# A change to a kernel

A Trainium2 kernel in Tile for eight cores. Each change is traced through the code before it is run; then its result is given, and at the end why.

## The kernel

This version passes the check below.

~~~python
from concourse import mybir
import concourse.bass as bass
from concourse.masks import make_identity
from concourse.replica_groups import get_cc_xor_peer_info
BF = mybir.dt.bfloat16
F32 = mybir.dt.float32
I32 = mybir.dt.int32
ALU = mybir.AluOpType
AF = mybir.ActivationFunctionType
POOL = mybir.EngineType.Pool
PE, SP = mybir.EngineType.PE, mybir.EngineType.SP
EPS = 1e-5
SCALE = 96.0 ** -0.5
ALL = [list(range(8))]
ARMS = 256
def input_shard_spec():
    return {
        "x": (("core_a", "core_b"), "hbm", None),
        "ctx_4096": (("core_a", "core_b"), None, None),
    }
def route(arm, xor):
    p = get_cc_xor_peer_info(arm.logical, xor, node_id_4=arm.node_id_4)
    return dict(pid=p.peer_pid, routing_id=p.peer_routing_id, dma_engine_mask=p.peer_dma_mask)
def kernel(tc, ins, outs):
    nc = tc.nc
    x, ctx = ins["x"], ins["ctx_4096"]
    Wq, Wk, Wv, Wo = (ins["L0_xattn_" + n] for n in ("Wq", "Wk", "Wv", "Wo"))
    gate_w, up_w, down_w, fc1_w, fc2_w, exp_w, gamma, beta = (
        ins["L0_ffn_" + n]
        for n in ("gate_w", "up_w", "down_w", "fc1_w", "fc2_w", "expert_w", "ln_gamma", "ln_beta")
    )
    out = outs[0]
    with (
        tc.sbuf_pool(name="w", bufs=1) as wp,
        tc.sbuf_pool(name="a", bufs=1) as ap,
        tc.sbuf_pool(name="t", bufs=2) as tp,
        tc.psum_pool(name="psb", bufs=2) as psb,
        tc.psum_pool(name="pss", bufs=4) as pss,
        tc.manual_schedule(engines={PE, SP}),
    ):
        wsrc = wp.tile([128, 512], BF, name="wsrc")
        nc.vector.memset(wsrc[:], 0.0)
        eps = wp.tile([128, 1], F32, name="eps")
        nc.vector.memset(eps[:], EPS)
        warm = pss.tile([128, 512], F32, name="sm")
        for _ in range(11):
            nc.tensor.matmul(warm[:], lhsT=wsrc[:, :128], rhs=wsrc[:], start=True, stop=True)
        wdst = wp.tile([128, 1], F32, name="wdst")
        nc.scalar.activation(wdst[:], eps[:], AF.Sqrt)
        xo = ap.tile([128, 2, 1024], BF, name="xo")
        for t in range(2):
            nc.sync.dma_start(out=xo[:, t, :], in_=x[0, t * 128 : t * 128 + 128, :])
        hT = ap.tile([128, 8, 320], BF, name="hT")
        nc.sync.dma_start_transpose(out=hT[:, :, 256:320], in_=ctx[0])
        def load_T(w, rows, name, tag=None, width=None, cuts=()):
            n = w.shape[1] // 128
            full = wp.tile([128, width or n * rows], BF, name=name, tag=tag or name)
            t = full[:, : n * rows].rearrange("p (k r) -> p k r", r=rows)
            wfull[name] = full
            for a, b in zip((0,) + cuts, cuts + (rows,)):
                nc.sync.dma_start_transpose(out=t[:, :, a:b], in_=w[a:b, :])
                marks.append(t[0:1, 0, b - 1 : b])
            return t
        def load_N(w, name, pieces=1, tag=None):
            n = w.shape[0] // 128
            t = wp.tile([128, n, w.shape[1]], BF, name=name, tag=tag or name)
            for i in range(pieces):
                a, b = i * n // pieces, (i + 1) * n // pieces
                nc.sync.dma_start(out=t[:, a:b, :], in_=w[a * 128 : b * 128, :].rearrange("(k p) n -> p k n", p=128))
            return t
        wfull, marks = {}, []
        WkT = load_T(Wk, 384, "WkT")
        WvT = load_T(Wv, 384, "WvT")
        WqT = load_T(Wq, 1536, "WqT", tag="bigA", width=16384, cuts=(384, 768))
        ident = wp.tile([128, 128], BF, name="ident")
        make_identity(nc, ident[:])
        ones = wp.tile([128, 128], BF, name="ones")
        nc.gpsimd.memset(ones[:], 1.0)
        V = nc.vector
        def rsqrt(var, r):
            nc.scalar.activation(r, var, AF.Sqrt, bias=eps[:, 0:1])
            V.reciprocal(r, r)
        def ln_stats(srcs):
            st = tp.tile([128, len(srcs), 6], F32, name="st")
            for i, s in enumerate(srcs):
                V.bn_stats(out=st[:, i, :], in_=s)
            mv = tp.tile([128, 2], F32, name="mv")
            V.bn_aggr(out=mv[:], in_=st[:].rearrange("p a b -> p (a b)"))
            r = tp.tile([128, 1], F32, name="r")
            rsqrt(mv[:, 1:2], r[:])
            return mv, r
        cnt = [0]
        def evac(o, i):
            cnt[0] += 1
            (nc.vector.tensor_copy if cnt[0] % 2 else nc.scalar.copy)(o, i)
        def ln(src):
            mv, r = ln_stats([src[:, :512], src[:, 512:]])
            xn = tp.tile([128, 1024], BF, name="xn")
            V.tensor_scalar(
                out=xn[:], in0=src, scalar1=mv[:, 0:1], scalar2=r[:, 0:1], op0=ALU.subtract, op1=ALU.mult
            )
            return xn
        def tr(xn, dst, cp=evac):
            for g in range(2):
                pt = pss.tile([128, 4, 128], BF, name="sm")
                for j in range(4):
                    nc.tensor.transpose(pt[:, j, :], xn[:, (4 * g + j) * 128 : (4 * g + j + 1) * 128], ident[:])
                cp(dst[:, 4 * g : 4 * g + 4, :], pt[:])
        for t in range(2):
            tr(ln(xo[:, t, :]), hT[:, :, t * 128 : (t + 1) * 128])
        PIECES = [(0, 0, 96, 0, 0), (0, 96, 32, 1, 0), (1, 0, 32, 1, 32), (1, 32, 32, 1, 64), (1, 64, 64, 2, 0),
                  (2, 0, 32, 2, 64), (2, 32, 32, 3, 0), (2, 64, 32, 3, 32), (2, 96, 32, 3, 64)]
        def proj96(WT, base, dst, n, w, dve):
            ps = pss.tile([128, 512], F32, name="sm")
            for k in range(8):
                nc.tensor.matmul(
                    ps[:, :n],
                    lhsT=WT[:, k, base + 128 * w : base + 128 * w + 128],
                    rhs=hT[:, k, 0:n],
                    start=(k == 0),
                    stop=(k == 7),
                )
            for tl, p0, c, h, d0 in PIECES:
                if tl == w:
                    (nc.vector.tensor_copy if h in dve else nc.scalar.copy)(dst[d0 : d0 + c, h, 0:n], ps[p0 : p0 + c, :n])
        kT = ap.tile([96, 4, 320], BF, name="kT")
        kO = ap.tile([96, 4, 320], BF, name="kO")
        vT = ap.tile([128, 2, 4, 97], BF, name="vT")
        vO = ap.tile([128, 2, 4, 97], BF, name="vO")
        vC = ap.tile([128, 4, 97], BF, name="vC")
        for w in range(3):
            proj96(WkT, 0, kT, 320, w, (0, 2))
        nc.gpsimd.memset(vT[:, :, :, 96:97], 1.0)
        nc.gpsimd.memset(vC[:], 0.0)
        for g in range(4):
            lo = 64 * (g % 2)
            nc.gpsimd.memset(vC[lo : lo + 64, g, 96:97], 1.0)
        for t in range(2):
            ps = pss.tile([128, 512], F32, name="sm")
            for k in range(8):
                nc.tensor.matmul(
                    ps[:, :384], lhsT=hT[:, k, t * 128 : (t + 1) * 128], rhs=WvT[:, k, :], start=(k == 0), stop=(k == 7)
                )
            evac(vT[:, t, :, 0:96], ps[:, :384].rearrange("p (h d) -> p h d", d=96))
        ps = pss.tile([128, 512], F32, name="sm")
        for k in range(8):
            for j in range(2):
                nc.tensor.matmul(
                    ps[64 * j : 64 * j + 64, :384],
                    lhsT=hT[:, k, 256:320],
                    rhs=WvT[:, k, :],
                    start=(k == 0),
                    stop=(k == 7),
                )
        for j in range(2):
            evac(
                vC[64 * j : 64 * j + 64, j::2, 0:96],
                ps[64 * j : 64 * j + 64, :384].rearrange("p (h d) -> p h d", d=96)[:, j::2, :],
            )
        for m in marks:
            nc.gpsimd.tensor_copy(kO[0:1, 0, 0:1], m[0:1])
        with tc.collective(replica_groups=ALL, shared_outs=[kO[:], vO[:]], sems=2, alternate_barrier_sems=True) as cc:
            for arm in tc.SwitchCoreId([POOL], n=ARMS):
                r = route(arm, 1)
                n = r["dma_engine_mask"].bit_count()
                cc.remote_dma(kO[:], kT[:], remote_sem=cc.sems[0], **r)
                cc.remote_dma(vO[:], vT[:], remote_sem=cc.sems[1], **r)
                cc.wait_inc(cc.sems[0], n, acquire=[kO[:]])
                cc.wait_inc(cc.sems[1], n, acquire=[vO[:]])
        wfull["WoT"] = wp.tile([128, 16384], BF, name="WoT", tag="bigB")
        WoT = wfull["WoT"][:, :12288].rearrange("p (k r) -> p k r", r=1024)
        nc.gpsimd.tensor_copy(WoT[0:1, 0, 0:1], kO[0:1, 0, 0:1])
        nc.gpsimd.tensor_copy(WoT[0:1, 0, 0:1], vO[0:1, 0, 0, 0:1])
        for a in (0, 512):
            nc.sync.dma_start_transpose(out=WoT[:, :, a : a + 512], in_=Wo[a : a + 512, :])
        nc.gpsimd.memset(wfull["WoT"][:, 12288:16384], 0.0)
        up = wp.tile([128, 8, 2048], BF, name="up")
        fc1 = wp.tile([128, 8, 512], BF, name="fc1")
        nc.sync.dma_start(out=fc1[:], in_=fc1_w[:, :].rearrange("(k p) n -> p k n", p=128))
        gw = load_N(gate_w, "gw")
        for i in range(2):
            nc.sync.dma_start(
                out=up[:, 4 * i : 4 * i + 4, :], in_=up_w[512 * i : 512 * i + 512, :].rearrange("(k p) n -> p k n", p=128)
            )
        ex = load_N(exp_w, "ex")
        fc2 = load_N(fc2_w, "fc2")
        gb = wp.tile([128, 2, 1024], BF, name="gb", tag="WvT")
        gam, bet = gb[:, 0, :], gb[:, 1, :]
        gs = {f: ap.tile([128, 1024 // f], BF, name="gs%d" % f) for f in (2, 4)}
        nc.sync.dma_start(out=gam, in_=gamma[:].unsqueeze(0).to_broadcast([128, 1024]))
        nc.sync.dma_start(out=bet, in_=beta[:].unsqueeze(0).to_broadcast([128, 1024]))
        for f, g in gs.items():
            n, w = 128 // f, 1024 // f
            for j in range(f):
                nc.sync.dma_start(
                    out=g[n * j : n * j + n, :], in_=gamma[w * j : w * j + w].unsqueeze(0).to_broadcast([n, w])
                )
        dn = load_N(down_w, "dn", 2, tag="bigA")
        qT = ap.tile([128, 16, 256], BF, name="qT")[0:96]
        oT = ap.tile([128, 12, 256], BF, name="oT")
        P, PT, OB = {}, {}, {}
        def Q(g, w):
            proj96(WqT, 384 * g, qT[:, 4 * g : 4 * g + 4, :], 256, w, ((0, 2), (0, 1, 2), range(4), range(4))[g])
        def S(g, t):
            if t % 2 == 0:
                P[g, t // 2] = tp.tile([128, 2, 1024], BF, name="P", bufs=6)
            src = kT if t < 2 else kO
            ps = psb.tile([128, 2, 512], F32, name="big")
            for j in range(2):
                nc.tensor.matmul(
                    ps[:, j, :],
                    lhsT=src[:, g, (t % 2) * 128 : (t % 2) * 128 + 128],
                    rhs=qT[:, 4 * g + 2 * j : 4 * g + 2 * j + 2, :],
                    start=True,
                    stop=True,
                )
            nc.scalar.activation(P[g, t // 2][:, t % 2, :], ps[:].rearrange("p a b -> p (a b)"), AF.Exp, scale=SCALE)
        def T(g0):
            pt = PT[g0] = PT[g0 + 1] = tp.tile([128, 1024], BF, name="pt")
            ps = psb.tile([128, 2, 512], F32, name="big")
            for j in range(2):
                for g in range(2):
                    nc.tensor.matmul(
                        ps[64 * g : 64 * g + 64, j, :],
                        lhsT=kT[:, g0 + g, 256:320],
                        rhs=qT[:, 4 * (g0 + g) + 2 * j : 4 * (g0 + g) + 2 * j + 2, :],
                        start=True,
                        stop=True,
                    )
            nc.scalar.activation(pt[:], ps[:].rearrange("p a b -> p (a b)"), AF.Exp, scale=SCALE)
        def AV(g, q):
            ps = pss.tile([128, 512], F32, name="sm")
            for h in range(4):
                c0 = h * 256 + q * 128
                o = ps[:, h * 97 : h * 97 + 97]
                for t in range(4):
                    vv = (vT if t < 2 else vO)[:, t % 2, g, :]
                    nc.tensor.matmul(
                        o, lhsT=P[g, t // 2][:, t % 2, c0 : c0 + 128], rhs=vv, start=(t == 0), stop=False
                    )
                nc.tensor.matmul(o, lhsT=PT[g][:, c0 : c0 + 128], rhs=vC[:, g, :], start=False, stop=True)
            pv = ps[:, 0:388].rearrange("p (h d) -> p h d", d=97)
            rc = tp.tile([128, 4, 1], F32, name="rc")
            nc.vector.reciprocal(rc[:], pv[:, :, 96:97])
            ob = OB[g, q] = tp.tile([128, 384], BF, name="ob", bufs=3)
            nc.vector.tensor_tensor(
                out=ob[:].rearrange("p (h d) -> p h d", d=96),
                in0=pv[:, :, 0:96],
                in1=rc[:].to_broadcast([128, 4, 96]),
                op=ALU.mult,
            )
        def OT(g, q):
            pt2 = pss.tile([128, 3, 128], BF, name="sm")
            for j in range(3):
                nc.tensor.transpose(pt2[:, j, :], OB[g, q][:, 128 * j : 128 * j + 128], ident[:])
            V.tensor_copy(oT[:, 3 * g : 3 * g + 3, q * 128 : q * 128 + 128], pt2[:])
        Q(0, 0), Q(0, 1), Q(0, 2)
        Q(1, 0), Q(1, 1), S(0, 0), Q(1, 2), S(0, 1)
        Q(2, 0), T(0), Q(2, 1), S(0, 2), Q(2, 2), S(0, 3)
        S(1, 0), S(1, 1), AV(0, 0), S(1, 2), AV(0, 1), OT(0, 0), S(1, 3), OT(0, 1)
        S(2, 0), Q(3, 0), S(2, 1), Q(3, 1), S(2, 2), Q(3, 2), S(2, 3), AV(1, 0), T(2), AV(1, 1)
        S(3, 0), OT(1, 0), S(3, 1), AV(2, 0), S(3, 2), OT(1, 1), S(3, 3), AV(2, 1), OT(2, 0), AV(3, 0), OT(2, 1), AV(3, 1)
        x1 = [tp.tile([128, 1024], F32, name="x1", tag="P", bufs=6) for _ in range(2)]
        nT = ap.tile([128, 8, 256], BF, name="nT", tag="hT")
        rwb = ap.tile([128, 256], F32, name="rwb")
        xn2 = [None, None]
        def wo(q, ps, n, cs):
            for c in cs:
                nc.tensor.matmul(
                    ps,
                    lhsT=oT[:, c, q * 128 : q * 128 + 128],
                    rhs=WoT[:, c, n * 512 : n * 512 + 512],
                    start=(c == 0),
                    stop=(c == 11),
                )
        st2 = [tp.tile([128, 2, 6], F32, name="st2") for _ in range(2)]
        def add_x(q, ps, n):
            cs = slice(n * 512, n * 512 + 512)
            V.tensor_tensor(out=x1[q][:, cs], in0=ps, in1=xo[:, q, cs], op=ALU.add)
            V.bn_stats(out=st2[q][:, n, :], in_=x1[q][:, cs])
        def ln2(q):
            mv = tp.tile([128, 2], F32, name="mv")
            V.bn_aggr(out=mv[:], in_=st2[q][:].rearrange("p a b -> p (a b)"))
            r = tp.tile([128, 1], F32, name="r")
            rsqrt(mv[:, 1:2], r[:])
            xn2[q] = tp.tile([128, 1024], BF, name="xn")
            V.tensor_scalar(
                out=xn2[q][:], in0=x1[q][:], scalar1=mv[:, 0:1], scalar2=r[:, 0:1], op0=ALU.subtract, op1=ALU.mult
            )
        def bank():
            return psb.tile([128, 2, 512], F32, name="big")[:, 0, :]
        pw = [bank(), bank()]
        wo(0, pw[0], 0, range(9))
        wo(0, pw[1], 1, range(3))
        OT(3, 0)
        wo(0, pw[1], 1, range(3, 6))
        wo(0, pw[0], 0, range(9, 12))
        add_x(0, pw[0], 0)
        OT(3, 1)
        wo(0, pw[1], 1, range(6, 12))
        add_x(0, pw[1], 1)
        ln2(0)
        pw = [bank(), bank()]
        for c in range(0, 8, 4):
            for n in range(2):
                wo(1, pw[n], n, range(c, c + 4))
        tr(xn2[0], nT[:, :, 0:128])
        for n in range(2):
            wo(1, pw[n], n, range(8, 12))
        for n in range(2):
            add_x(1, pw[n], n)
        ln2(1)
        ev = wfull["WoT"]
        GROUPS = [(0, 1), (128, 2), (192, 4), (224, 4)]
        sizes = [8192 // f for _, f in GROUPS]
        evs = [
            ev[:, sum(sizes[:i]) : sum(sizes[: i + 1])].rearrange("p (s c) -> p s c", s=8) for i in range(4)
        ]
        xe = wp.tile([128, 2, 4, 256], BF, name="xe", tag="WkT")
        xl, eo = xe[:, 0], xe[:, 1]
        xbc = ap.tile([128, 2048], BF, name="xbc", tag="qT")
        res = [xbc[:, sum(sizes[:i]) // 8 : sum(sizes[: i + 1]) // 8] for i in range(4)]
        pms = {}
        for f in (2, 4):
            n = 128 // f
            pms[f] = ap.tile([128, 128], F32, name="pm%d" % f)
            for i in range(f):
                for j in range(f):
                    nc.gpsimd.tensor_scalar(
                        out=pms[f][n * i : n * i + n, n * j : n * j + n],
                        in0=ident[n * i : n * i + n, n * i : n * i + n],
                        scalar1=1.0 / f,
                        scalar2=None,
                        op0=ALU.mult,
                    )
        def residual(i):
            r0, f = GROUPS[i]
            n, w, t, p = 128 // f, 1024 // f, r0 // 128, r0 % 128
            for j in range(f):
                nc.gpsimd.tensor_tensor(
                    out=res[i][n * j : n * j + n, :],
                    in0=x1[t][p : p + n, w * j : w * j + w],
                    in1=bet[p : p + n, w * j : w * j + w],
                    op=ALU.add,
                )
        def gate(q):
            rows = slice(q * 128, q * 128 + 128)
            ps = pss.tile([128, 512], F32, name="sm")
            for k in range(8):
                nc.tensor.matmul(ps[:, :8], lhsT=nT[:, k, rows], rhs=gw[:, k, :], start=(k == 0), stop=(k == 7))
            m8 = tp.tile([128, 8], F32, name="m8")
            V.max(out=m8[:], in_=ps[:, :8])
            rw = tp.tile([128, 1], F32, name="rw")
            V.tensor_tensor(out=rw[:], in0=m8[:, 0:1], in1=m8[:, 1:2], op=ALU.add)
            dg = tp.tile([128, 2, 128], BF, name="dg")
            V.tensor_scalar(out=dg[:, 0, :], in0=ident[:], scalar1=rw[:, 0:1], scalar2=None, op0=ALU.mult)
            V.scalar_tensor_tensor(
                out=dg[:, 1, :], in0=ident[:], scalar=rw[:, 0:1], in1=dg[:, 0, :], op0=ALU.mult, op1=ALU.subtract
            )
            return dg
        def lat1(q):
            rows = slice(q * 128, q * 128 + 128)
            ps = pss.tile([128, 4, 128], F32, name="sm")
            for m in range(4):
                for k in range(8):
                    nc.tensor.matmul(
                        ps[:, m, :],
                        lhsT=fc1[:, k, m * 128 : m * 128 + 128],
                        rhs=nT[:, k, rows],
                        start=(k == 0),
                        stop=(k == 7),
                    )
            nc.scalar.copy(xl[:, :, rows], ps[:])
        def lat2(q, dg):
            rows = slice(q * 128, q * 128 + 128)
            ps2 = pss.tile([128, 512], F32, name="sm")
            for j in range(2):
                nc.tensor.matmul(ps2[:, :128], lhsT=ones[:], rhs=dg[:, j, :], start=(j == 0), stop=(j == 1))
            nc.scalar.copy(rwb[:, rows], ps2[:, :128])
            ps = pss.tile([128, 4, 128], F32, name="sm")
            for m in range(4):
                for k in range(4):
                    nc.tensor.matmul(
                        ps[:, m, :],
                        lhsT=ex[:, k, m * 128 : m * 128 + 128],
                        rhs=xl[:, k, rows],
                        start=(k == 0),
                        stop=(k == 3),
                    )
            V.tensor_tensor(
                out=eo[:, :, rows],
                in0=ps[:],
                in1=rwb[:, rows].unsqueeze(1).to_broadcast([128, 4, 128]),
                op=ALU.mult,
            )
        def upj(q, h, i4):
            rows = slice(q * 128, q * 128 + 128)
            ps = pss.tile([128, 4, 128], F32, name="sm")
            for i in range(4):
                for k in range(8):
                    nc.tensor.matmul(
                        ps[:, i, :],
                        lhsT=up[:, k, (4 * i4 + i) * 128 : (4 * i4 + i + 1) * 128],
                        rhs=nT[:, k, rows],
                        start=(k == 0),
                        stop=(k == 7),
                    )
            r = tp.tile([128, 4, 128], BF, name="relu")
            nc.scalar.activation(r[:], ps[:], AF.Relu)
            V.tensor_tensor(out=h[:, 4 * i4 : 4 * i4 + 4, :], in0=r[:], in1=r[:], op=ALU.mult)
        def out_rows(i):
            r0, f = GROUPS[i]
            n, w, t, p = 128 // f, 1024 // f, r0 // 128, r0 % 128
            halves = 2 if f == 1 else 1
            w2 = 512 if f == 1 else w
            st = tp.tile([128, 2, 6], F32, name="st")
            pp = []
            for b in range(halves):
                ps = pss.tile([128, 512], F32, name="sm")
                for m in range(20):
                    l, wt = (eo[:, m, r0 : r0 + n], fc2[:, m, :]) if m < 4 else (h[t][:, m - 4, p : p + n], dn[:, m - 4, :])
                    for j in range(f):
                        nc.tensor.matmul(
                            ps[n * j : n * j + n, :w2],
                            lhsT=l,
                            rhs=wt[:, (b + j) * w2 : (b + j + 1) * w2],
                            start=(m == 0),
                            stop=(m == 19),
                            **({"tile_position": (0, n * j)} if f == 4 else {}),
                        )
                V.bn_stats(out=st[:, b, :], in_=ps[:, :w2])
                pp.append(ps)
            return st, pp, w2
        def finish(i, st, pp, w2):
            f = GROUPS[i][1]
            mv = tp.tile([128, 3], F32, name="mv3")
            V.bn_aggr(out=mv[:, 0:2], in_=st[:, 0 : len(pp), :].rearrange("p a b -> p (a b)"))
            var, mean, gm = mv[:, 1:2], mv[:, 0:1], gam
            if f > 1:
                gm = gs[f]
                V.scalar_tensor_tensor(out=var, in0=mean, scalar=mean, in1=var, op0=ALU.mult, op1=ALU.add)
                V.tensor_scalar(out=mv[:, 2:3], in0=mean, scalar1=-1.0, scalar2=None, op0=ALU.mult)
                pc = pss.tile([128, 512], F32, name="sm")
                nc.tensor.matmul(pc[:, 0:3], lhsT=pms[f][:], rhs=mv[:], start=True, stop=True)
                d = tp.tile([128, 4], F32, name="d")
                V.tensor_copy(d[:, 0:3], pc[:, 0:3])
                V.scalar_tensor_tensor(
                    out=d[:, 3:4], in0=d[:, 0:1], scalar=d[:, 2:3], in1=d[:, 1:2], op0=ALU.mult, op1=ALU.add
                )
                mean, var = d[:, 0:1], d[:, 3:4]
            r = tp.tile([128, 1], F32, name="r")
            t1 = []
            for b, ps in enumerate(pp):
                z = tp.tile([128, 512], BF, name="z")
                V.scalar_tensor_tensor(
                    out=z[:, :w2], in0=ps[:, :w2], scalar=mean, in1=gm[:, b * w2 : b * w2 + w2], op0=ALU.subtract, op1=ALU.mult
                )
                t1.append(z)
            rsqrt(var, r[:])
            for b, z in enumerate(t1):
                cs = slice(b * w2, b * w2 + w2)
                V.scalar_tensor_tensor(
                    out=evs[i][:, 0, cs], in0=z[:, :w2], scalar=r[:, 0:1], in1=res[i][:, cs], op0=ALU.mult, op1=ALU.add
                )
        def send(cc, i):
            view = evs[i]
            for arm in tc.SwitchCoreId([POOL], n=ARMS):
                rank = arm.logical % 8
                if rank:
                    cc.remote_dma(view[:, rank, :], view[:, 0, :], remote_sem=cc.sems[i], **route(arm, rank))
                else:
                    if i == 0:
                        cc.wait_entry_barrier(synchronizes=[ev[:]])
                    total = sum(route(arm, s)["dma_engine_mask"].bit_count() for s in range(1, 8))
                    cc.wait_inc(cc.sems[i], total, acquire=[view[:, 1:8, :]])
        dst = out[:, :, :].rearrange("b (hh r) c -> r (b hh) c", hh=2)
        def store(i):
            r0, f = GROUPS[i]
            n, w = 128 // f, 1024 // f
            for j in range(f):
                (nc.scalar if i == 3 and j % 2 else nc.sync).dma_start(
                    out=dst[r0 : r0 + n, :, w * j : w * j + w], in_=evs[i][n * j : n * j + n]
                )
        h = [tp.tile([128, 16, 128], BF, name="h", tag="P", bufs=6) for _ in range(2)]
        residual(0)
        for i in range(1, 4):
            residual(i)
        with tc.collective(replica_groups=ALL, shared_outs=[ev[:]], sems=4, alternate_barrier_sems=True) as cc:
            dg = gate(0)
            lat1(0), upj(0, h[0], 0), upj(0, h[0], 1)
            tr(xn2[1], nT[:, :, 128:256])
            lat2(0, dg)
            upj(0, h[0], 2), upj(0, h[0], 3)
            dg = gate(1)
            lat1(1)
            y = out_rows(0)
            upj(1, h[1], 0)
            finish(0, *y)
            send(cc, 0), store(0)
            lat2(1, dg)
            for i4 in range(1, 4):
                upj(1, h[1], i4)
            for i in range(1, 4):
                finish(i, *out_rows(i))
                send(cc, i), store(i)
~~~

## The check

Each version is built for the chip and then run in the instruction-level simulator with its race detector on. The run must end, and the outputs must be finite and agree with the reference within bounds. A version can fail by a data race, a semaphore race, a deadlock, NaN or inf, wrong values, a read of memory that it has not written, or a refusal by the build. The simulator fills memory that was never written with NaN and refuses most reads of bytes that still belong to an earlier tile. Tile gives a tile its slot at its first write; tiles of one tag take their slots in the order in which the code first writes them, while other ready work may be reordered; a deadlock over slots is found when the kernel is built. The race detector takes semaphore waits and drains, with what follows from them, as order. Queue order serves between TensorE's matmuls and transposes, except in the row-tile case below; on another engine it does not order a compute instruction's write after an earlier compute instruction's read, whatever the distance. It also counts as data races, when nothing orders them, two engines on one PSUM bank and 32-partition quadrant, reads included; two matmuls from different row tiles of one tiling mode into one bank and quadrant; and two Pool instructions in which different Q7 cores both read or both write the same 16 partitions, the cores being counted from each operand's start partition. A wait on an engine's compute instruction covers its earlier compute instructions. Most reads of SBUF or PSUM bytes last written under another tensor's name are refused, padding included.

## Change 1, to the kernel above

~~~diff
--- before.py
+++ after.py
@@ -13,6 +13,7 @@
 SCALE = 96.0 ** -0.5
 ALL = [list(range(8))]
 ARMS = 256
+SAFE_LO, SAFE_HI = 1e-30, 1e30
 def input_shard_spec():
     return {
         "x": (("core_a", "core_b"), "hbm", None),
@@ -74,6 +75,8 @@
         WqT = load_T(Wq, 1536, "WqT", tag="bigA", width=16384, cuts=(384, 768))
         ident = wp.tile([128, 128], BF, name="ident")
         make_identity(nc, ident[:])
+        onef = wp.tile([128, 1], F32, name="onef")
+        nc.vector.memset(onef[:], 1.0)
         ones = wp.tile([128, 128], BF, name="ones")
         nc.gpsimd.memset(ones[:], 1.0)
         V = nc.vector
@@ -198,6 +201,7 @@
         dn = load_N(down_w, "dn", 2, tag="bigA")
         qT = ap.tile([128, 16, 256], BF, name="qT")[0:96]
         oT = ap.tile([128, 12, 256], BF, name="oT")
+        rcs = ap.tile([128, 32], F32, name="rcs")
         P, PT, OB = {}, {}, {}
         def Q(g, w):
             proj96(WqT, 384 * g, qT[:, 4 * g : 4 * g + 4, :], 256, w, ((0, 2), (0, 1, 2), range(4), range(4))[g])
@@ -240,13 +244,13 @@
                     )
                 nc.tensor.matmul(o, lhsT=PT[g][:, c0 : c0 + 128], rhs=vC[:, g, :], start=False, stop=True)
             pv = ps[:, 0:388].rearrange("p (h d) -> p h d", d=97)
-            rc = tp.tile([128, 4, 1], F32, name="rc")
-            nc.vector.reciprocal(rc[:], pv[:, :, 96:97])
+            rc = rcs[:, 8 * g + 4 * q : 8 * g + 4 * q + 4].unsqueeze(2)
+            nc.vector.reciprocal(rc, pv[:, :, 96:97])
             ob = OB[g, q] = tp.tile([128, 384], BF, name="ob", bufs=3)
             nc.vector.tensor_tensor(
                 out=ob[:].rearrange("p (h d) -> p h d", d=96),
                 in0=pv[:, :, 0:96],
-                in1=rc[:].to_broadcast([128, 4, 96]),
+                in1=rc.to_broadcast([128, 4, 96]),
                 op=ALU.mult,
             )
         def OT(g, q):
@@ -260,6 +264,54 @@
         S(1, 0), S(1, 1), AV(0, 0), S(1, 2), AV(0, 1), OT(0, 0), S(1, 3), OT(0, 1)
         S(2, 0), Q(3, 0), S(2, 1), Q(3, 1), S(2, 2), Q(3, 2), S(2, 3), AV(1, 0), T(2), AV(1, 1)
         S(3, 0), OT(1, 0), S(3, 1), AV(2, 0), S(3, 2), OT(1, 1), S(3, 3), AV(2, 1), OT(2, 0), AV(3, 0), OT(2, 1), AV(3, 1)
+        okm = ap.tile([128, 2, 32], F32, name="okm")
+        bad = ap.tile([1, 1], I32, name="bad")
+        def guard():
+            V.tensor_scalar(out=okm[:, 0, :], in0=rcs[:], scalar1=SAFE_LO, scalar2=None, op0=ALU.is_gt)
+            V.scalar_tensor_tensor(
+                out=okm[:, 1, :], in0=rcs[:], scalar=SAFE_HI, in1=okm[:, 0, :], op0=ALU.is_lt, op1=ALU.mult
+            )
+        def guard_sum():
+            ps = pss.tile([128, 512], F32, name="sm")
+            nc.tensor.matmul(ps[0:1, 0:32], lhsT=onef[:], rhs=okm[:, 1, :], start=True, stop=True)
+            n = tp.tile([1, 1], F32, name="nok")
+            V.tensor_reduce(out=n[:], in_=ps[0:1, 0:32], axis=mybir.AxisListType.X, op=ALU.add)
+            V.tensor_scalar(out=bad[:], in0=n[:], scalar1=4095.5, scalar2=None, op0=ALU.is_lt)
+        def exact_attention():
+            for g in range(4):
+                for q in range(2):
+                    ob = OB[g, q] = tp.tile([128, 384], BF, name="ob", bufs=3)
+                    for h in range(4):
+                        ps = [pss.tile([128, 512], F32, name="sm") for _ in range(2)]
+                        ql = qT[:, 4 * g + h, q * 128 : q * 128 + 128]
+                        nc.tensor.matmul(ps[0][:, :320], lhsT=ql, rhs=kT[:, g, :], start=True, stop=True)
+                        nc.tensor.matmul(ps[1][:, :256], lhsT=ql, rhs=kO[:, g, 0:256], start=True, stop=True)
+                        mx = tp.tile([128, 3], F32, name="mx")
+                        V.tensor_reduce(out=mx[:, 0:1], in_=ps[0][:, :320], axis=mybir.AxisListType.X, op=ALU.max)
+                        V.tensor_reduce(out=mx[:, 1:2], in_=ps[1][:, :256], axis=mybir.AxisListType.X, op=ALU.max)
+                        V.tensor_tensor(out=mx[:, 2:3], in0=mx[:, 0:1], in1=mx[:, 1:2], op=ALU.max)
+                        V.tensor_scalar(out=mx[:, 2:3], in0=mx[:, 2:3], scalar1=-SCALE, scalar2=None, op0=ALU.mult)
+                        pf = tp.tile([128, 2048], BF, name="pf", tag="P", bufs=6)
+                        p, pT = pf[:, 0:640], pf[:, 640:1280].rearrange("p (t q) -> p t q", t=5)
+                        c = 256 + 64 * (g % 2)
+                        V.memset(p[:, 256:384], 0.0)
+                        for o, i in ((p[:, 0:256], ps[0][:, :256]), (p[:, c : c + 64], ps[0][:, 256:320]), (p[:, 384:640], ps[1][:, :256])):
+                            nc.scalar.activation(o, i, AF.Exp, bias=mx[:, 2:3], scale=SCALE)
+                        for t0, n in ((0, 3), (3, 2)):
+                            pt = pss.tile([128, 4, 128], BF, name="sm")
+                            for t in range(n):
+                                nc.tensor.transpose(pt[:, t, :], p[:, (t0 + t) * 128 : (t0 + t + 1) * 128], ident[:])
+                            V.tensor_copy(pT[:, t0 : t0 + n, :], pt[:, 0:n, :])
+                        po = pss.tile([128, 512], F32, name="sm")
+                        vs = (vT[:, 0, g, :], vT[:, 1, g, :], vC[:, g, :], vO[:, 0, g, :], vO[:, 1, g, :])
+                        for t, v in enumerate(vs):
+                            nc.tensor.matmul(po[:, :97], lhsT=pT[:, t, :], rhs=v, start=(t == 0), stop=(t == 4))
+                        rc = tp.tile([128, 1], F32, name="rc1")
+                        V.reciprocal(rc[:], po[:, 96:97])
+                        V.tensor_scalar(
+                            out=ob[:, 96 * h : 96 * h + 96], in0=po[:, 0:96], scalar1=rc[:, 0:1], scalar2=None, op0=ALU.mult
+                        )
+                    OT(g, q)
         x1 = [tp.tile([128, 1024], F32, name="x1", tag="P", bufs=6) for _ in range(2)]
         nT = ap.tile([128, 8, 256], BF, name="nT", tag="hT")
         rwb = ap.tile([128, 256], F32, name="rwb")
@@ -290,23 +342,30 @@
         def bank():
             return psb.tile([128, 2, 512], F32, name="big")[:, 0, :]
         pw = [bank(), bank()]
+        guard()
         wo(0, pw[0], 0, range(9))
         wo(0, pw[1], 1, range(3))
         OT(3, 0)
+        guard_sum()
         wo(0, pw[1], 1, range(3, 6))
         wo(0, pw[0], 0, range(9, 12))
-        add_x(0, pw[0], 0)
         OT(3, 1)
         wo(0, pw[1], 1, range(6, 12))
-        add_x(0, pw[1], 1)
+        flag = nc.values_load(bad[:], min_val=0, max_val=1)
+        with tc.If(flag == 1):
+            exact_attention()
+            for n in range(2):
+                wo(0, pw[n], n, range(12))
+        for n in range(2):
+            add_x(0, pw[n], n)
         ln2(0)
         pw = [bank(), bank()]
-        for c in range(0, 8, 4):
+        for c in range(0, 10, 5):
             for n in range(2):
-                wo(1, pw[n], n, range(c, c + 4))
+                wo(1, pw[n], n, range(c, c + 5))
         tr(xn2[0], nT[:, :, 0:128])
         for n in range(2):
-            wo(1, pw[n], n, range(8, 12))
+            wo(1, pw[n], n, range(10, 12))
         for n in range(2):
             add_x(1, pw[n], n)
         ln2(1)
~~~

### Trace

1. Hunks in order.
- `SAFE_LO, SAFE_HI`: two constants.
- `onef`: F32 [128,1] in `wp`, memset to 1.0 on VectorE.
- `rcs`: F32 [128,32] in `ap`.
- `AV`: the rotating `rc` tile gives way to four columns of `rcs`.
- New `okm`, `bad`, `guard`, `guard_sum`, `exact_attention`: tags `sm`, `nok`, `ob`, `mx`, `P`, `rc1`.
- Main line: guard calls, a register load `flag`, a `tc.If`; both `add_x(0, ...)` calls move behind it; the second `wo` loop steps by 5 and ends with `range(10, 12)`.

2. Are all bytes of `rcs` written before `guard()` reads `rcs[:]`? `AV(g, q)` writes columns 8g+4q to 8g+4q+4. AV(0,0) gives 0–3, AV(1,1) gives 12–15, AV(3,1) gives 28–31. The schedule calls all eight pairs, AV(3,1) last, and `guard()` follows. All 32 columns on 128 partitions are written under the name `rcs`. `rc` is an AP [128,4,1] matching `pv[:, :, 96:97]`, and its broadcast to [128,4,96] has the earlier shape. No unwritten byte is met.

3. Guard arithmetic. `okm[:,0]` is 1 where rcs > 1e-30. `okm[:,1]` is (rcs < 1e30) times that. Both SBUF inputs start at partition 0, so the two-quadrant hazard is not raised. The matmul with `onef` as [128,1] stationary and a [128,32] moving operand gives 32 sums of 128 each on partition 0. `tensor_reduce` gives 4096 when all hold; 4096 < 4095.5 is false, so `bad` is 0. One miss gives 4095, which sets 1. These integers are exact in fp32. Both matmul operands are F32, K is 128, and the output of 32 columns fits one bank. VectorE reads one PSUM tensor and writes SBUF; `bad` is an I32 in SBUF. All are legal.

4. Which value will the flag take? `rcs` is the reciprocal of a sum of 576 exponentials. The lines do not print the inputs, but the unshifted softmax passes, so the sums are positive and finite. Reciprocals between 1e-30 and 1e30 mean a zero flag. Both paths are nevertheless traced.

5. Flag load: `nc.values_load(bad[:], min_val=0, max_val=1)` reads one I32 written just before by VectorE under the tile's own name. Tile's access history gives the wait. 0 and 1 lie inside the stated bounds. Each core decides for itself; is anything in the branch shared between cores? It contains no remote DMA and no collective. The first `tc.collective` closed earlier and the second opens later, so differing flags cannot strand a peer.

6. Does the If, as a discrete unit, deadlock over engines or slots? PE and SP keep written order. SP's last work ahead of it is the loads up to `dn`, which take `bigA` after `Q(3, 2)` has read WqT; that is earlier on PE. Tag `big`: two slots, both held by `pw[0]` and `pw[1]` through the branch. `exact_attention` uses no `big` tile, and the next `bank()` pair is first written after the `add_x` calls. Tag `P`: six slots; all eight P tiles are last read by AV(3,1), before the If. `x1` tiles are created earlier but first written in `add_x`, after the branch, so in writing order `pf` precedes x1. 32 `pf` tiles rotate through six slots, each dead after its `po` matmuls.

7. Tag `sm`, four slots, inside the branch. First head: `ps[0]`, `ps[1]`, `pt`, `pt`, then `po` as fifth. `po` takes the slot of `ps[0]`, whose readers (the max, two Exps) end before the `po` matmuls can run. A later head starts the same way, since `po` is read by VectorE before reuse matters. On OT, `pt2` is one more rotation. Tag `ob`: three slots; OB[3,0] and OB[3,1] were consumed by `OT(3, 0)` and `OT(3, 1)`, both ahead of the If. No circular wait appears.

8. Content if the branch is taken. For g=1, c is 320: the zero memset covers 256:384, then Exps fill 0:256, 320:384 and 384:640. All 640 columns are written, and `pT` uses 640:1280 in five blocks, 3 plus 2. Block 2 pairs with `vC[:, g, :]`, whose live rows for odd g start at 64, and whose other rows are zero. The bias of -SCALE times the maximum agrees with Exp's scale. Column 96 gives the sum. `OT(g, q)` then refills `oT`, and `wo(0, pw[n], n, range(12))` opens with start=True, which the Trainium skill says clears the accumulate bits over its bank and quadrants, so the old sum is overwritten. q=1's products come later and read the new `oT`.

9. Ordering on PSUM. `pw[0]` and `pw[1]` are separate two-bank tiles, so their accumulation groups never share a bank. `guard_sum` uses its own `sm` bank between the open groups. Do the moved `add_x` reads meet PE's writes? Both follow the If, so VectorE must wait for the last matmul, in or before the branch; Tile supplies that dependency.

10. The new second loop: c=0 gives chunks 0–4, c=5 gives 5–9, then 10–11. Twelve chunks per n, start at 0, stop at 11. Chunks 9–11 for q=1 come from `OT(3, 1)`, which is now before it. The count is right.

11. Space per partition, padded to 32 bytes. `wp`: 132,800. `ap`: 36,192 for xo, hT, kT, kO, vT, vO, vC, gs, qT, oT, rwb and pms. `tp`: P 24,576, xn 4,096, pt 4,096, ob 2,304, dg 1,024, relu 2,048, z 2,048, small tags 704: 40,896. Together 209,888. Added: onef 32, rcs 128, okm 256, bad 32, nok 64, mx 64, rc1 64, less rc 64: 576. 210,464 against about 208 KiB, which the Trainium skill states as usable. It fits by about 2,400 bytes.

12. Lifetimes past the branch: `qT` is now read inside the If, and `xbc` under tag `qT` is first written in `residual`, later. `kT`, `kO`, `vT`, `vO`, `vC` have no sharer of their tags. `WoT` is likewise still whole, as `evs` writes start in `finish`.

13. Weighing: no certain fault stands. The riskiest new access is the conditional rewriting of `oT` and `pw` against later readers; it closes on `add_x` and the q=1 `wo` coming after the If. What remains is how the builder takes an If under the manual PE and SP order, which the printed lines do not decide. The forecast is a pass.

Verdict before the run: it passes the check (chance of passing: 77 in 100).

### Result

The version passed the check.

## Why change 1 passed

A near version deadlocked:

~~~text
concourse.bass_interp.DeadlockException: Deadlock detected!
Tile big_1868 (needed by I-1869, InstMatmult from kernel.py::287) is waiting for a slot of tag 'big' (without tag= or offset=, a tile's tag is its name) of pool 'psb' (bufs=2); all of that tag's slots are held by big_1809, big_1810.
Tile pf_2068 (needed by I-2069, InstMemset from kernel.py::297) is waiting for a slot of tag 'P' of pool 't' (bufs=6); all of that tag's slots are held by pf_1876, pf_1907, pf_1938, pf_1969, pf_2006, pf_2037.
If the tiles on a line above must be live at the same time, raise bufs= for their tag or give some of them another tag.
[cut]
~~~

From that version to this one:

~~~diff
--- before.py
+++ after.py
@@ -283,11 +283,11 @@
                     ob = OB[g, q] = tp.tile([128, 384], BF, name="ob", bufs=3)
                     for h in range(4):
-                        ps = psb.tile([128, 2, 512], F32, name="big")
+                        ps = [pss.tile([128, 512], F32, name="sm") for _ in range(2)]
                         ql = qT[:, 4 * g + h, q * 128 : q * 128 + 128]
-                        nc.tensor.matmul(ps[:, 0, :320], lhsT=ql, rhs=kT[:, g, :], start=True, stop=True)
-                        nc.tensor.matmul(ps[:, 1, :256], lhsT=ql, rhs=kO[:, g, 0:256], start=True, stop=True)
+                        nc.tensor.matmul(ps[0][:, :320], lhsT=ql, rhs=kT[:, g, :], start=True, stop=True)
+                        nc.tensor.matmul(ps[1][:, :256], lhsT=ql, rhs=kO[:, g, 0:256], start=True, stop=True)
                         mx = tp.tile([128, 3], F32, name="mx")
-                        V.tensor_reduce(out=mx[:, 0:1], in_=ps[:, 0, :320], axis=mybir.AxisListType.X, op=ALU.max)
-                        V.tensor_reduce(out=mx[:, 1:2], in_=ps[:, 1, :256], axis=mybir.AxisListType.X, op=ALU.max)
+                        V.tensor_reduce(out=mx[:, 0:1], in_=ps[0][:, :320], axis=mybir.AxisListType.X, op=ALU.max)
+                        V.tensor_reduce(out=mx[:, 1:2], in_=ps[1][:, :256], axis=mybir.AxisListType.X, op=ALU.max)
                         V.tensor_tensor(out=mx[:, 2:3], in0=mx[:, 0:1], in1=mx[:, 1:2], op=ALU.max)
                         V.tensor_scalar(out=mx[:, 2:3], in0=mx[:, 2:3], scalar1=-SCALE, scalar2=None, op0=ALU.mult)
@@ -296,5 +296,5 @@
                         c = 256 + 64 * (g % 2)
                         V.memset(p[:, 256:384], 0.0)
-                        for o, i in ((p[:, 0:256], ps[:, 0, :256]), (p[:, c : c + 64], ps[:, 0, 256:320]), (p[:, 384:640], ps[:, 1, :256])):
+                        for o, i in ((p[:, 0:256], ps[0][:, :256]), (p[:, c : c + 64], ps[0][:, 256:320]), (p[:, 384:640], ps[1][:, :256])):
                             nc.scalar.activation(o, i, AF.Exp, bias=mx[:, 2:3], scale=SCALE)
                         for t0, n in ((0, 3), (3, 2)):
~~~

The easiest place to break was slot use inside the `tc.If`. `pw = [bank(), bank()]` takes both slots of tag `big` (`bufs=2`), and `wo(0, ...)` fills them before the branch. They stay live past it: the branch may rewrite them with `wo(0, pw[n], n, range(12))`, and `add_x(0, pw[n], n)` reads them only after it. A `big` tile first written inside the branch can therefore never get a slot.

The line that keeps it right is `ps = [pss.tile([128, 512], F32, name="sm") for _ in range(2)]`, which draws on the four `sm` slots. Each head takes five `sm` tiles, whose readers all lie inside the branch; the readers of the earlier `sm` tiles lie before it.

The near version had `psb.tile([128, 2, 512], F32, name="big")` there. Its message says `big_1868`, needed by a matmul, waits while `big_1809` and `big_1810` hold all slots; these are the two `pw` tiles, since only `[bank(), bank()]` makes two `big` tiles ahead of the branch one right after the other. The line about `pf_2068` is likely a consequence: heads stalled behind that matmul keep their six `P` slots.

The deciding rule comes from the message and the code: a tag's slot frees only after its holder's last access, and here that access, the read in `add_x`, has to follow the block that holds the waiter, since the branch may rewrite `pw`. The near version failed while being built. Whether the simulated run took the branch is not shown, so the fallback's values count as not run.

On a chip. No chip run of this version is shown, and a pass in the simulator leaves that open.

The trace in hindsight. The forecast was right. Step 6 decided it, with "`exact_attention` uses no `big` tile"; step 7 followed the `sm` rotation that replaces it.

Step 6 is false at "all eight P tiles are last read by AV(3,1)": only P[3,0] and P[3,1] are; P[0,0] and P[0,1], for example, are last read by AV(0,1). All eight are still dead before the If.

The counts hold on recounting: 32 `pf` tiles, 576 bytes added, 210,464 in all, about 2,400 to spare.

The pass settles the doubt in step 13 over an If under the manual PE and SP order. Step 4 rested on inputs that are not printed, so the fallback path stays not run.

To carry over. When a fallback block placed in a Tile `If` allocates from a pool, list the tiles of each tag that are live across the block: if they hold all of the tag's slots until a reader that has to follow the block, a tile of that tag inside cannot be placed.
